# A change to a kernel

A Trainium2 kernel in raw Bass. Each change is traced through the code before it is run; then its result is given, and at the end why.

## The inputs

From the reference program:

~~~python
kernel_name = 'mk_recurrent_d4_jaxref_r8_752bb3'
~~~

The reference program's inputs, by name, type and shape:

~~~text
L0_attn_query: float32 [4, 1024, 128]
L0_attn_in_proj_w: float32 [384, 128]
L0_attn_out_proj_w: float32 [128, 128]
L0_ffn_W_r: float32 [128, 128]
L0_ffn_W_k: float32 [128, 128]
L0_ffn_W_v: float32 [128, 128]
L0_ffn_mu_r: float32 [128]
L0_ffn_mu_k: float32 [128]
L1_attn_Wq: float32 [128, 128]
L1_attn_bq: float32 [128]
L1_attn_Wk: float32 [128, 128]
L1_attn_bk: float32 [128]
L1_attn_Wv: float32 [128, 128]
L1_attn_bv: float32 [128]
L1_attn_Wo: float32 [128, 128]
L1_attn_bo: float32 [128]
L1_ffn_Wg: float32 [128, 8]
L1_ffn_bg: float32 [8]
L1_ffn_W1: float32 [8, 128, 256]
L1_ffn_b1: float32 [8, 256]
L1_ffn_W2: float32 [8, 256, 128]
L1_ffn_b2: float32 [8, 128]
L2_attn_Wq: float32 [128, 128]
L2_attn_bq: float32 [128]
L2_attn_Wk: float32 [128, 128]
L2_attn_bk: float32 [128]
L2_attn_Wv: float32 [128, 128]
L2_attn_bv: float32 [128]
L2_attn_Wo: float32 [128, 128]
L2_attn_bo: float32 [128]
L2_attn_W1: float32 [128, 512]
L2_attn_b1: float32 [512]
L2_attn_W2: float32 [512, 128]
L2_attn_b2: float32 [128]
L2_attn_g1: float32 [128]
L2_attn_beta1: float32 [128]
L2_attn_g2: float32 [128]
L2_attn_beta2: float32 [128]
L2_ffn_gate_w: float32 [128, 8]
L2_ffn_gate_b: float32 [8]
L2_ffn_w1: float32 [8, 128, 512]
L2_ffn_b1: float32 [8, 512]
L2_ffn_w2: float32 [8, 512, 128]
L2_ffn_b2: float32 [8, 128]
L3_attn_ln_w: float32 [128]
L3_attn_ln_b: float32 [128]
L3_attn_in_proj_w: float32 [644, 128]
L3_attn_conv_w: float32 [384, 4]
L3_attn_conv_b: float32 [384]
L3_attn_dt_bias: float32 [4]
L3_attn_A_log: float32 [4]
L3_attn_Dvec: float32 [4]
L3_attn_rms_w: float32 [256]
L3_attn_out_proj_w: float32 [128, 256]
L3_ffn_wqkv: float32 [2, 128, 1536]
L3_ffn_q_scale: float32 [2, 64]
L3_ffn_k_scale: float32 [2, 64]
L3_ffn_wo: float32 [2, 512, 128]
L3_ffn_ln_g: float32 [2, 128]
L3_ffn_ln_b: float32 [2, 128]
L3_ffn_w1: float32 [2, 128, 682]
L3_ffn_b1: float32 [2, 682]
L3_ffn_w2: float32 [2, 341, 128]
L3_ffn_b2: float32 [2, 128]
~~~

## The kernel

This version passes the check below. Parts that the changes do not touch are left out, as marked.

~~~python
from contextlib import ExitStack, contextmanager
import numpy as np
import concourse.bass as bass
from concourse import mybir
F32 = mybir.dt.float32
BF16 = mybir.dt.bfloat16
U32 = mybir.dt.uint32
ALU = mybir.AluOpType
ACT = mybir.ActivationFunctionType
AX = mybir.AxisListType
B, T, C = 4, 1024, 128
P = 128
NT = T // P
HALF = 512
NH, DH = 16, 8
GH = 4
# ... lines 17 to 129 left out
def local_tables():
    D, W = 64, 64
    half = np.arange(0, D, 2)
    fr = np.arange(T)[:, None] / 10000.0 ** (half / D)[None, :]
    sc = ((half + 0.4 * D) / (1.4 * D))[None, :] ** ((np.arange(T) - T // 2) / (W // 2))[:, None]
# ... lines 135 to 148 left out
        S = {n: sems.enter_context(self.nc.semaphore(f"{kind}_{n}_{self.n}")) for n in names}
        self.stale, before = self.stale_next, self.sems_before
# ... lines 151 to 167 left out
def weave(*streams):
    heads = [[next(s, None), s] for s in streams]
    while True:
# ... lines 171 to 173 left out
        first = min(left, key=lambda h: h[0])
        first[0] = next(first[1], None)
def load_constants(net):
    nc = net.nc
    with net.phase("load", ["landed", "done"]) as (S, blk), blk as block:
        @block.sync
        def _(sp):
            for dst, src in net.loads:
                sp.dma_start(dst, src).then_inc(S["landed"], 16)
            sp.wait_ge(S["landed"], 16 * len(net.loads))
        @block.vector
        def _(dve):
            dve.wait_ge(S["landed"], 16 * len(net.loads))
# ... lines 187 to 189 left out
def layer_norm(net, src, dst_tok=None, dst_ch=None, gamma=None, beta=None, load=None, settle=None):
    nc = net.nc
    with net.phase("ln", ["landed", "stat", "var", "std", "rstd", "norm", "turned"]) as (S, blk):
# ... lines 193 to 200 left out
        with blk as block:
            @block.sync
            def _(sp):
# ... lines 204 to 206 left out
                if load is not None:
                    sp.dma_start(src[:, :, :], load).then_inc(S["landed"], 16)
            @block.vector
            def _(dve):
                if load is not None:
                    dve.wait_ge(S["landed"], 16)
# ... lines 213 to 218 left out
                nc.vector.tensor_scalar(std[:, :], mv[:, :, 1], EPS, None, ALU.add).then_inc(S["var"], 1)
# ... lines 220 to 246 left out
def attention_memory(net):
    with ExitStack() as keep:
        def kept(name, shape, dt=F32):
            return keep.enter_context(net.nc.sbuf_tensor(f"{name}_{net.n}", shape, dt))
        net.qs = [kept(f"qs{i}", [P, 2, GH, HALF], BF16) for i in range(2)]
        net.ks = [kept(f"ks{i}", [P, GH, T], BF16) for i in range(2)]
        net.prob = kept("prob", [P, PROBS, GH, HALF])
        net.vst = kept("vst", [P, 2, NT, GH, 32])
        net.mhalf = kept("mhalf", [P, 2, GH, 4, 2])
        net.mrow = kept("mrow", [P, 2, GH * 4])
        net.neg = kept("neg", [GH * 4, 2, 3, P], BF16)
        net.nrest = kept("nrest", [GH * 4, P])
        net.osb = kept("osb", [P, 2, HALF])
        net.rec = kept("rec", [P, 4, GH])
        net.small = kept("ffn_small", [P, SMALL])
        yield
PROBS = 3
SMALL = 3720
def load_stack(net, sp, g, landed):
    for r in range(3):
        for i in range(2):
            sp.dma_start(net.qs[g % 2][24 * r:24 * r + 24, i, :, :],
                         net.q_scr[GH * g:GH * g + GH, :, :, i * HALF:(i + 1) * HALF].rearrange("h a d t -> (a d) h t")).then_inc(landed, 16)
        sp.dma_start(net.ks[g % 2][24 * r:24 * r + 24, :, :],
# ... lines 271 to 277 stand in the diff
        self.land = 17.0 if rope else 12.0
        flat = net.prob[:, :, :, :].rearrange("p b h c -> p (b h c)")
        self.part = [net.qs[1][:, :, :, :].rearrange("p i h c -> p (i h c)")[:, 0:3 * T].rearrange("p (a t) -> p a t", a=3),
                     net.ks[1][:, 0:3, :]]
        self.ta = flat[:, 0:2 * T].rearrange("p (u c) -> p u c", u=4)
        self.tb = flat[:, 2 * T:3 * T].rearrange("p (u c) -> p u c", u=2)
        self.rest = net.vst[:, :, :, :, :].rearrange("p b t h d -> p (b t h d)").rearrange("p (u c) -> p u c", u=4)
    def start(self, S, pa, pb, pv):
        self.S, self.pa, self.pb, self.pv = S, pa, pb, pv
    def tensor(self, pe):
        nc, S, w = self.net.nc, self.S, self.w
        for u, (m, c) in enumerate(self.units):
            yield 0.2 + 1.8 * u
            x = self.src_ch[:, c * HALF:(c + 1) * HALF]
            if u >= 2:
                pe.wait_ge(S["value"], u - 1)
# ... lines 294 to 296 left out
            last.then_inc(S["product"], 1)
        for t in range(NT):
# ... lines 299 to 302 left out
            if t % 4 == 3:
                last.then_inc(S["vmm"], 1)
    def vector(self, dve):
        net, nc, S, bias, bias_s = self.net, self.net.nc, self.S, self.bias, self.bias_s
        ta, tb, rest = self.ta, self.tb, self.rest
        for u, (m, c) in enumerate(self.units):
            cs = slice(c * HALF, (c + 1) * HALF)
            yield 2.0 + 1.9 * u
            dve.wait_ge(S["product"], u + 1)
            if self.rope:
                bq = 0.0 if bias is None else bias["qk"[m]]
                bs = 0.0 if bias_s is None else bias_s["qk"[m]]
                if u >= 2:
                    dve.wait_ge(S["sum"], u - 1)
                nc.vector.scalar_tensor_tensor(out=tb[:, u % 2, :], in0=self.pb[u % 2], scalar=bs, in1=net.rope_sin[:, cs],
                                               op0=ALU.add, op1=ALU.mult).then_inc(S["s"], 1)
                nc.vector.scalar_tensor_tensor(out=rest[:, u, :], in0=self.pa[u % 2], scalar=bq, in1=net.rope_cos[:, cs],
                                               op0=ALU.add, op1=ALU.mult).then_inc(S["value"], 1)
                dve.wait_ge(S["s"], u + 1)
                dve.wait_ge(S["value"], u + 1)
                nc.vector.tensor_tensor(ta[:, u, :], rest[:, u, :], tb[:, u % 2, :], ALU.add).then_inc(S["sum"], 1)
            else:
                nc.vector.tensor_scalar(ta[:, u, :], self.pa[u % 2], bias["qk"[m]], None, ALU.add).then_inc(S["value"], 1)
        for i in range(2):
            yield 10.5 + i
            dve.wait_ge(S["vmm"], i + 1)
            dst = net.v_tok[:, 4 * i:4 * i + 4, :]
            src = self.pv[i].rearrange("p (t c) -> p t c", t=4)
            if bias is None:
                nc.vector.tensor_copy(dst, src).then_inc(S["vout"], 1)
            else:
                nc.vector.tensor_tensor(dst, src, bias["v"].unsqueeze(1).broadcast_to([P, 4, C]), ALU.add).then_inc(S["vout"], 1)
    def scalar(self, act):
        nc, S, part = self.net.nc, self.S, self.part
        steps = sorted([(3.5 + 1.9 * u, 0, u) for u in range(4)] + [(6.3 + 1.9 * u, 1, u) for u in range(4)])
        for at, a, u in steps:
            m, c = self.units[u]
            cs = slice(c * HALF, (c + 1) * HALF)
            yield at
            if a == 0:
                act.wait_ge(S["sum" if self.rope else "value"], u + 1)
                nc.scalar.activation(part[m][:, 0, cs], self.ta[:, u, :], ACT.Copy).then_inc(S["p1"], 1)
# ... lines 345 to 350 stand in the diff
        nc.gpsimd.memset(net.ks[0][64:96, :, :].bitcast(U32), 0x3F803F80).then_inc(S["ones"], 1)
        pool.wait_ge(S["ones"], 1)
        steps = sorted([(4.7 + 1.9 * u, 0, u) for u in range(4)] + [(7.4 + 1.9 * u, 1, u) for u in range(4)])
        for at, a, u in steps:
            m, c = self.units[u]
            cs = slice(c * HALF, (c + 1) * HALF)
            yield at
            if a == 0:
                pool.wait_ge(S["p1"], u + 1)
                nc.gpsimd.tensor_tensor(self.rest[:, u, :], self.ta[:, u, :], part[m][:, 0, cs], ALU.subtract).then_inc(S["r1"], 1)
            else:
                pool.wait_ge(S["p2"], u + 1)
                nc.gpsimd.tensor_tensor(part[m][:, 2, cs], self.rest[:, u, :], part[m][:, 1, cs], ALU.subtract).then_inc(S["p3"], 1)
        yield self.land + 6.0
        pool.wait_ge(S["k_others"], 16 * 5)
# ... lines 366 to 374 stand in the diff
        for a in range(5):
            sp.dma_start(net.k_scr[0:GH, a], part[1][first, a % 3, :]).then_inc(S["k_first"], 16)
        sp.wait_ge(S["ones"], 1)
        sp.wait_ge(S["k_first"], 16 * 5)
# ... lines 379 to 393 stand in the diff
            sp.dma_start(net.q_scr[GH:NH, a], part[0][others, a, :]).then_inc(S["stored"], 16)
        sp.wait_ge(S["stored"], 16 * 3)
        sp.wait_ge(S["ones1"], 1)
        load_stack(net, sp, 1, S["stack1"])
class Clock:
    def __init__(self, marks):
        self.marks = marks
    def at(self, y):
        return y + sum(n for m, n in self.marks if m <= y)
    def inside(self, i, share):
        return self.marks[i][0] + sum(n for _, n in self.marks[:i]) + 0.99 * share * self.marks[i][1]
NEG = 5.0
def attention_layer(net, mode, scale, proj, ffn):
    nc = net.nc
    R = 9 * DH
# ... lines 409 to 413 left out
    def queries_of(kt):
        return {"full": (0, T), "causal": (kt * P, T), "band": (kt * P, min(kt + 3, NT) * P)}[mode]
    blocks, opens, closes = [], [], []
    for e, (g, hf) in enumerate(batches):
        opens.append(len(blocks))
        for kt in range(NT):
            lo, hi = queries_of(kt)
            q0, q1 = max(lo, hf * HALF), min(hi, (hf + 1) * HALF)
            if q0 < q1:
                blocks.append((e, kt, q0, q1))
        closes.append(len(blocks) - 1)
    pieces = []
    for b, (e, kt, q0, q1) in enumerate(blocks):
# ... lines 427 to 429 left out
    for e, (g, hf) in enumerate(batches):
        row = []
        for t in range(4 * hf, 4 * hf + 4):
            lo, hi = keys_of(t)
            for i, k0 in enumerate(range(lo, hi, HALF)):
# ... lines 435 to 437 left out
                row += [(t, k0, k1, h, n, i) for h in range(0, GH, n)]
        fills.append(row)
    fills_before = [sum(len(r) for r in fills[:e]) for e in range(NB + 1)]
    def score_masks(kt, q0, q1):
        lo = queries_of(kt)[0]
# ... lines 443 to 455 left out
    def block_cost(b):
        _, kt, q0, q1 = blocks[b]
        return 4 * ((q1 - q0) / 2400 + 0.05 * len(score_masks(kt, q0, q1))) + max(0.4, (q1 - q0) * 0.00195)
# ... lines 459 to 463 left out
    max_time = [sum(map(reduce_cost, r)) + 1.4 for r in fills] + [0.0]
    pe_time = [sum(block_cost(b) for b in range(opens[e], closes[e] + 1)) + sum(map(fill_cost, fills[e + 1] if e + 1 < NB else []))
# ... lines 466 to 471 left out
    for b, (e, *_) in enumerate(blocks):
        if b == opens[e]:
            spent, whole = 0.0, sum(block_cost(x) for x in range(opens[e], closes[e] + 1))
# ... lines 475 to 512 left out
    for i, (_, kind, e, _) in enumerate(side):
        if kind == "out":
            turned[e] = i + 1
    names = ["stored", "stack0", "stack1", "neg_landed", "mx_full", "mx_used", "combined", "neg", "neg_step", "scores", "exped", "summed",
             "o_copied", "v_ready", "v_init", "init", "recip"]
    with net.phase("att", names + proj.names + ffn.names) as (S, blk):
        net.stale_next = net.stale_next + ffn.used_up
        qs, ks, prob, vst, mhalf, mrow, neg, nrest, osb, rec = (net.qs, net.ks, net.prob, net.vst, net.mhalf, net.mrow, net.neg,
# ... lines 521 to 531 left out
        def transfers(sp):
            yield -2.0
            net.clear_previous(sp)
            for e, (g, hf) in enumerate(batches):
# ... lines 536 to 541 left out
                for a in range(3):
                    sp.dma_start(qs[g % 2][R + a:R + a + 1, hf, :, :], neg[:, hf, a, :]).then_inc(S["neg_landed"], 16)
                if hf == 0 and 1 <= g and g + 1 < NG:
                    yield clock.at(begin[e]) + 0.6
                    sp.wait_ge(S["scores"], GH * (closes[e - 1] + 1))
                    load_stack(net, sp, g + 1, stack[(g + 1) % 2])
            sp.wait_ge(S["neg_landed"], 48 * NB)
        def scores(pe):
            def values(b):
                e, kt, q0, q1 = blocks[b]
# ... lines 552 to 556 left out
                pe.wait_ge(S["exped"], GH * (b + 1))
# ... lines 558 to 562 left out
            for b, (e, kt, q0, q1) in enumerate(blocks):
                g, hf = batches[e]
                for h in range(GH):
# ... lines 566 to 569 left out
                    if u == 0:
                        pe.wait_ge(S["value"], 4)
                        pe.wait_ge(S["vout"], 2)
# ... lines 573 to 585 left out
        def maxima(pe):
            for i, (at, kind, e, n) in enumerate(side):
# ... lines 588 to 594 left out
                if kind == "fill":
                    t, k0, k1, h0, heads, _ = fills[e][n]
                    w = k1 - k0
                    if hf == 0 and n == 0:
                        if g == 0:
                            pe.wait_ge(S["first"], 16 * 6)
                            pe.wait_ge(S["vmm"], 2)
                        else:
                            pe.wait_ge(stack[g % 2], stacked(g))
                    if e == 1 and n == 0:
                        pe.wait_ge(S["second"], 16 * 3)
# ... lines 606 to 613 left out
                elif kind == "max":
                    pe.wait_ge(S["combined"], e + 1)
                    nc.tensor.transpose(bank[0:GH * 4, 0:P], mrow[:, hf, :], net.ident).then_inc(S["mx_full"], 1)
# ... lines 617 to 621 left out
        def exponentials(act):
            for b, (e, kt, q0, q1) in enumerate(blocks):
                for h in range(GH):
# ... lines 625 to 627 left out
                    if u == 0:
                        act.wait_ge(S["p3"], 4)
# ... lines 630 to 642 left out
        def reductions(dve):
# ... lines 644 to 646 left out
            small = outs = 0
            for i, (at, kind, e, n) in enumerate(side):
# ... lines 649 to 651 left out
                if kind == "fill":
                    t, k0, k1, h0, heads, part = fills[e][n]
# ... lines 654 to 659 left out
                elif kind == "max":
# ... lines 661 to 668 left out
                    dve.wait_ge(S["neg_step"], small + 1)
                    nc.vector.scalar_tensor_tensor(out=nrest[:, :], in0=m, scalar=-1.0, in1=neg[:, hf, 0, :],
                                                   op0=ALU.mult, op1=ALU.subtract).then_inc(S["neg_step"], 1)
                    dve.wait_ge(S["neg_step"], small + 2)
                    nc.vector.tensor_copy(neg[:, hf, 1, :], nrest[:, :]).then_inc(S["neg_step"], 1)
                    dve.wait_ge(S["neg_step"], small + 3)
# ... lines 675 to 678 left out
                else:
# ... lines 680 to 682 left out
                    nc.vector.reciprocal(rec[:, :, :], o[:, :, :, DH]).then_inc(S["recip"], 1)
# ... lines 684 to 688 left out
        def stationary_values(pool):
            yield max(proj.land, 14.0)
            pool.wait_ge(S["p3"], 4)
            nc.gpsimd.memset(vst[:, :, :, :, :], 0.0).then_inc(S["v_init"], 1)
            pool.wait_ge(S["v_init"], 1)
            nc.gpsimd.memset(vst[:, :, :, :, DH:DH + 1].rearrange("p b t h o -> p (b t h) o"), 1.0).then_inc(S["v_init"], 1)
            pool.wait_ge(S["v_init"], 2)
            for g in range(NG):
                yield clock.at(begin[2 * g - 2] + 3.0) if g >= 2 else max(proj.land, 14.0) + 1.0
                if g == 0:
                    pool.wait_ge(S["vout"], 2)
                if g >= 2:
                    pool.wait_ge(S["summed"], closes[2 * g - 3] + 1)
                nc.gpsimd.tensor_copy(vst[:, g % 2, :, :, 0:DH],
                                      net.v_tok[:, :, g * GH * DH:(g + 1) * GH * DH].rearrange(
                                          "p t (h d) -> p t h d", h=GH)).then_inc(S["v_ready"], 1)
# ... lines 705 to 720 left out
def linear_tok(net, src_tok, w, dst_tok, bias=None, plus=None):
    nc = net.nc
    with net.phase("lin", ["turned", "ch", "product", "added"]) as (S, blk):
# ... lines 724 to 726 left out
        with blk as block:
# ... lines 728 to 731 left out
            def _(pe):
# ... lines 733 to 736 left out
                for i in range(2):
# ... lines 738 to 741 left out
                    last.then_inc(S["product"], 1)
# ... lines 743 to 748 left out
            def _(dve):
                for i in range(2):
                    dve.wait_ge(S["product"], i + 1)
# ... lines 752 to 755 left out
                    else:
                        nc.vector.tensor_tensor(d, o, bias.unsqueeze(1).broadcast_to([P, 4, C]), ALU.add).then_inc(S["added"], 1)
                if plus is not None:
                    dve.wait_ge(S["added"], 2)
                    nc.vector.tensor_tensor(dst_tok[:, :, :], dst_tok[:, :, :], plus[:, :, :], ALU.add).then_inc(S["added"], 1)
def gate_update(net, g_tok):
    nc = net.nc
    with net.phase("gate", ["silu", "product", "sum"]) as (S, blk):
        act_g = net.tmp("act_g", [P, NT, C])
        with blk as block:
# ... lines 766 to 773 left out
            def _(dve):
                for i in range(2):
                    ts = slice(4 * i, 4 * i + 4)
                    dve.wait_ge(S["silu"], i + 1)
                    nc.vector.tensor_tensor(act_g[:, ts, :], act_g[:, ts, :], net.s_tok[:, ts, :], ALU.mult).then_inc(S["product"], 1)
                    dve.wait_ge(S["product"], i + 1)
                    nc.vector.tensor_tensor(net.x_tok[:, ts, :], net.x_tok[:, ts, :], act_g[:, ts, :], ALU.add).then_inc(S["sum"], 1)
class RwkvFfn:
# ... lines 782 to 784 left out
        self.net, self.out_tok, self.used_up = net, out_tok, []
# ... lines 786 to 792 left out
        self.S = S
    def transfers(self, sp):
        net, S = self.net, self.S
# ... lines 796 to 804 left out
    def vector(self, dve):
        net, nc, S, W = self.net, self.net.nc, self.S, self.net.W
# ... lines 807 to 812 left out
        for mix, mu, done in ((self.xk, "l0_mu_k", S["mix_k"]), (self.xr, "l0_mu_r", S["mix_r"])):
            for i in range(2):
                cs = slice(i * HALF, (i + 1) * HALF)
                nc.vector.scalar_tensor_tensor(out=mix[:, cs], in0=diff[:, cs], scalar=W(mu), in1=prev[:, cs],
                                               op0=ALU.mult, op1=ALU.add).then_inc(done, 1)
        for i in range(2):
            yield 15.0 + i
            cs = slice(i * HALF, (i + 1) * HALF)
# ... lines 821 to 829 left out
        nc, S = self.net.nc, self.S
# ... lines 831 to 839 left out
        nc, S, W = self.net.nc, self.S, self.net.W
# ... lines 841 to 882 left out
        net, S, E = self.net, self.S, self.E
# ... lines 884 to 889 left out
        S = self.S
        yield 2.0
        act.wait_ge(S["ff_soft"], 3)
        self.net.nc.scalar.activation(self.lg, self.lg, ACT.Exp, scale=1.0 / temp).then_inc(S["ff_exp"], 1)
    def route_vector(self, dve, gate_b):
        net, nc, S, E = self.net, self.net.nc, self.S, self.E
# ... lines 896 to 933 left out
        self.net, self.out_tok = net, out_tok
        self.used_up = [net.early["w_experts"]]
        self.units = [(e, c) for e in range(self.E) for c in range(2)]
        cut = Cut(net.small)
# ... lines 938 to 941 left out
        cut = Cut(net.stream, 4096)
# ... lines 943 to 949 left out
        self.S, self.clock = S, clock
# ... lines 951 to 955 left out
        net, S = self.net, self.S
# ... lines 957 to 963 left out
        net, nc, S, E = self.net, self.net.nc, self.S, self.E
# ... lines 965 to 967 left out
        per = lambda a: a.broadcast_to([P, NT, E])
# ... lines 969 to 1005 left out
        nc, S = self.net.nc, self.S
# ... lines 1007 to 1018 left out
        net, nc, S, W, E = self.net, self.net.nc, self.S, self.net.W, self.E
# ... lines 1020 to 1112 left out
        self.net, self.out_tok = net, out_tok
# ... lines 1114 to 1116 left out
        cut = Cut(net.small)
# ... lines 1118 to 1137 left out
        self.S, self.clock = S, clock
# ... lines 1139 to 1145 left out
        net, S = self.net, self.S
# ... lines 1147 to 1153 left out
        net, nc, S, E, CAP = self.net, self.net.nc, self.S, self.E, self.CAP
# ... lines 1155 to 1173 left out
        net, nc, S, E, CAP = self.net, self.net.nc, self.S, self.E, self.CAP
# ... lines 1175 to 1225 left out
        nc, S, CAP, FB = self.net.nc, self.S, self.CAP, self.FB
# ... lines 1227 to 1238 left out
        net, nc, S, W, E, CAP, FB = self.net, self.net.nc, self.S, self.net.W, self.E, self.CAP, self.FB
# ... lines 1240 to 1245 left out
        nc.tensor.matmul(self.bank[:, 0, tot:2 * tot], net.K("ones"), masks, start=True, stop=True).then_inc(S["ff_cum"], 1)
# ... lines 1247 to 1298 left out
def mamba(net, tables):
    nc, W = net.nc, net.W
    H, D, N = 4, 64, 64
    DI = H * D
    blocks = [(0, 128), (128, 128), (256, N), (320, N)]
    with ExitStack() as keep:
# ... lines 1305 to 1314 left out
        with net.phase("m_proj", ["zero", "pre", "padded", "conv", "silu", "turned", "tok", "zmm", "z", "dtmm", "step", "exp", "ln", "nega"]) as (S, blk):
# ... lines 1316 to 1339 left out
            with blk as block:
# ... lines 1341 to 1347 left out
                def _(pe):
                    def pre(j):
                        c0, m = blocks[j]
# ... lines 1351 to 1398 left out
                def _(dve):
                    dve.wait_ge(S["dtmm"], 1)
                    nc.vector.tensor_tensor(u[:, :, :], pdt[:, :, :], W("l3_dtb").unsqueeze(1).broadcast_to([P, NT, H]), ALU.add).then_inc(S["step"], 1)
# ... lines 1402 to 1404 left out
                    nc.vector.tensor_scalar(v[:, :, :], e[:, :, :], 1.0, None, ALU.add).then_inc(S["step"], 1)
# ... lines 1406 to 1422 left out
                    for j, (c0, m) in enumerate(blocks):
# ... lines 1424 to 1428 left out
                        nc.vector.tensor_scalar(dst, src[:, 0:T], cw[:, 0:1], W(f"l3_cb{j}"), ALU.mult, ALU.add).then_inc(S["conv"], 1)
                        for k in range(1, 4):
                            dve.wait_ge(S["conv"], 4 * j + k)
                            nc.vector.scalar_tensor_tensor(out=dst, in0=src[:, k:k + T], scalar=cw[:, k:k + 1], in1=dst,
                                                           op0=ALU.mult, op1=ALU.add).then_inc(S["conv"], 1)
                        if j >= 1:
                            to_tok(dve, j - 1)
        with net.phase("m_decay", ["cums", "step", "exp", "state0"]) as (S, blk):
# ... lines 1437 to 1445 left out
            with blk as block:
# ... lines 1447 to 1450 left out
                def _(pe):
                    flat = da[:, :, :].rearrange("p t h -> p (t h)")
                    nc.tensor.matmul(pcum[:, 0:NT * H], net.K("tri"), flat, start=True, stop=True)
                    nc.tensor.matmul(pcum[:, NT * H:2 * NT * H], net.K("ones"), flat, start=True, stop=True).then_inc(S["cums"], 1)
# ... lines 1455 to 1476 left out
        with net.phase("m_scan", ["skip", "skipped", "gated", "sq", "rows", "diff", "decay", "gmm", "mt", "intra", "inter", "smm", "scaled", "state", "part", "y"]) as (S, blk):
            ex = net.tmp("ex", [P, 2, H, P])
            mt = net.tmp("mt", [P, 2, H, P])
            part = net.tmp("part", [P, 2, DI])
# ... lines 1481 to 1486 left out
            with blk as block:
# ... lines 1488 to 1491 left out
                def _(pool):
                    for t in range(NT):
                        nc.gpsimd.tensor_tensor(x_tok[:, t, :].rearrange("p (h d) -> p h d", h=H), x_tok[:, t, :].rearrange("p (h d) -> p h d", h=H),
                                                W("l3_dv").unsqueeze(2).broadcast_to([P, H, D]), ALU.mult).then_inc(S["skip"], 1)
                        pool.wait_ge(S["skip"], t + 1)
                        pool.wait_ge(S["y"], t + 1)
                        nc.gpsimd.tensor_tensor(y_tok[:, t, :], y_tok[:, t, :], x_tok[:, t, :], ALU.add).then_inc(S["skipped"], 1)
# ... lines 1499 to 1532 left out
                def _(act):
                    def squares(t):
                        act.wait_ge(S["gated"], t + 1)
                        if t >= 2:
                            act.wait_ge(S["sq"], t - 1)
                        nc.scalar.activation(junk[:, t % 2, :], y_tok[:, t, :], ACT.Square, accum_out=ss[:, t:t + 1]).then_inc(S["sq"], 1)
# ... lines 1539 to 1546 left out
                def _(dve):
# ... lines 1548 to 1554 left out
                    def output(t):
                        dve.wait_ge(S["inter"], t + 1)
                        nc.vector.tensor_tensor(hd(part[:, t % 2, :]), hd(py[:, t % 2, DI:2 * DI]), ecum[:, t, :].unsqueeze(2).broadcast_to([P, H, D]),
                                                ALU.mult).then_inc(S["part"], 1)
                        dve.wait_ge(S["part"], t + 1)
                        nc.vector.tensor_tensor(y_tok[:, t, :], py[:, t % 2, 0:DI], part[:, t % 2, :], ALU.add).then_inc(S["y"], 1)
                    differences(0)
                    for t in range(NT):
# ... lines 1563 to 1572 left out
                        nc.vector.tensor_tensor(hd(sdec[:, :]), hd(state[:, (t + 1) % 2, :]), etot[0:N, t, :].unsqueeze(2).broadcast_to([N, H, D]),
# ... lines 1574 to 1578 left out
                        nc.vector.tensor_tensor(state[:, t % 2, :], pn[0:N, t % 2, 0:DI], sdec[:, :], ALU.add).then_inc(S["state"], 1)
# ... lines 1580 to 1582 left out
        with net.phase("m_out", ["step", "std", "normed", "turned", "ch", "mm", "done", "tabs"]) as (S, blk):
# ... lines 1584 to 1587 left out
            with blk as block:
# ... lines 1589 to 1594 left out
                def _(dve):
# ... lines 1596 to 1600 left out
                    step(nc.vector.tensor_scalar(ss[:, :], ss[:, :], 1.0 / DI, EPS, ALU.mult, ALU.add))
# ... lines 1602 to 1606 left out
                    for i in range(2):
                        dve.wait_ge(S["mm"], i + 1)
                        nc.vector.tensor_tensor(net.s_tok[:, 4 * i:4 * i + 4, :], po[:, i, :].rearrange("p (t c) -> p t c", t=4),
                                                net.xn_tok[:, 4 * i:4 * i + 4, :], ALU.add).then_inc(S["done"], 1)
# ... lines 1611 to 1632 left out
def shift_tokens(net, src, dst):
    nc = net.nc
    HC = C // 2
    with net.phase("shift", ["mm", "low", "high"]) as (S, blk):
        ps = net.psum("ps", [P, NT, HC])
        with blk as block:
# ... lines 1639 to 1642 left out
            def _(pe):
                for t in range(NT):
                    last = nc.tensor.matmul(ps[:, t, :], net.K("shift"), src[:, t, HC:C], start=True, stop=(t == 0))
                    if t > 0:
                        last = nc.tensor.matmul(ps[:, t, :], net.K("carry"), src[:, t - 1, HC:C], start=False, stop=True)
# ... lines 1648 to 1655 left out
def local_block(net, d):
    nc, W = net.nc, net.W
    H, D = 8, 64
    IN = H * D
    WINDOW = 64
    HID = 341
    hb = [(0, 128), (128, 128), (256, 85)]
    with ExitStack() as keep:
        def kept(name, shape):
            return keep.enter_context(nc.sbuf_tensor(f"{name}{d}", shape, F32))
        v_l = kept("lv", [P, NT, IN])
        qt = kept("lqt", [P, H // 2, T])
# ... lines 1668 to 1674 stand in the diff
            sq = net.tmp("sq", [P, 2, 2, HALF])
            rk = net.tmp("rk", [P, 2, 4 * 4])
            pab = net.psum("pab", [P, 2, 2, HALF])
            pv = net.psum("pv", [P, 2, IN])
            pss = net.psum("pss", [P, HALF])
            prk = net.psum("prk", [P, HALF])
            ch = net.xn_ch
            low, high = slice(0, C // 2), slice(C // 2, C)
# ... lines 1683 to 1716 stand in the diff
                            pe.wait_ge(S["kinv"], n // 2 + 1)
                            if n >= 2:
                                pe.wait_ge(S["unit"], 2 * (n // 2))
                            for t in range(4):
                                for b in range(4):
                                    last = nc.tensor.matmul(prk[32 * b:32 * b + 32, t * P:(t + 1) * P],
                                                            rk[:, n // 2 % 2, 4 * t + b:4 * t + b + 1].broadcast_to([P, 32]), net.ident,
                                                            start=True, stop=True)
                            last.then_inc(S["spread"], 1)
# ... lines 1726 to 1729 left out
                    pe.wait_ge(S["first"], 1)
                    for n, (m, g, i) in enumerate(pairs):
                        if n == 0 or i != pairs[n - 1][2]:
                            pe.wait_ge(S["ch_lo"], i + 1)
                            pe.wait_ge(S["ch_hi"], i + 1)
                        if n >= 2:
                            pe.wait_ge(S["prod"], 4 * (n - 1))
                            pe.wait_ge(S["sq"], 2 * (n - 1))
                        for s in range(2):
                            c0 = m * IN + (2 * g + s) * P
                            last = nc.tensor.matmul(pab[:, n % 2, s, :], W(f"l3_wqkv{d}")[:, c0:c0 + P], ch[:, i * HALF:(i + 1) * HALF],
# ... lines 1741 to 1747 left out
                        nc.tensor.matmul(pv[:, n % 2, :], ch[:, n * P:(n + 1) * P], W(f"l3_wqkv{d}")[:, 2 * IN:3 * IN], start=True,
                                         stop=True).then_inc(S["vmm"], 1)
                        if n >= 1:
                            sums(n - 1)
                        if n >= 2:
                            spread(n - 2)
                    spread(NT - 2)
                    sums(NT - 1)
                @block.scalar
                def _(act):
                    def norms(n):
                        if pairs[n][0] == 1:
                            act.wait_ge(S["sums"], n + 1)
                            if n >= 4:
                                act.wait_ge(S["spread"], n // 2 - 1)
                            nc.scalar.activation(rk[:, n // 2 % 2, :], pss[:, ksum:ksum + 16], ACT.Sqrt).then_inc(S["kstd"], 1)
                    for i in range(2):
                        act.wait_ge(S["turned"], i + 1)
                        nc.scalar.activation(ch[low, i * HALF:(i + 1) * HALF], pv[low, i, :], ACT.Copy).then_inc(S["ch_lo"], 1)
                    for n in range(NT):
                        act.wait_ge(S["qkmm"], n + 1)
                        if n >= 2:
                            act.wait_ge(S["sums"], n - 1)
                        for s in range(2):
                            nc.scalar.activation(sq[:, n % 2, s, :], pab[:, n % 2, s, :], ACT.Square).then_inc(S["sq"], 1)
                        if n >= 1:
# ... lines 1774 to 1781 stand in the diff
                        if pairs[n][0] == 1:
                            r = rk[:, n // 2 % 2, :]
                            dve.wait_ge(S["kstd"], n // 2 + 1)
                            nc.vector.tensor_scalar(r, r, 1e-12, None, ALU.max).then_inc(S["clamp"], 1)
                            dve.wait_ge(S["clamp"], n // 2 + 1)
                            nc.vector.reciprocal(r, r).then_inc(S["kinv"], 1)
                    def units(n):
                        if pairs[n][0] == 1:
                            dve.wait_ge(S["spread"], n // 2 + 1)
                            for s in range(2):
                                dve.wait_ge(S["rot"], 2 * n + s + 1)
                                nc.vector.tensor_tensor(o[:, n % 4, s, :], prk[:, :], o[:, n % 4, s, :], ALU.mult).then_inc(S["unit"], 1)
                    nc.vector.memset(ch[high, 0:1], 0.0).then_inc(S["first"], 1)
# ... lines 1795 to 1798 left out
                    for n, (m, g, i) in enumerate(pairs):
                        cos, sin = (net.tabs[:, 2 * m + k, i * HALF:(i + 1) * HALF] for k in range(2))
                        dve.wait_ge(S["qkmm"], n + 1)
                        if n >= 2:
                            dve.wait_ge(S["rot"], 2 * (n - 1))
                        if n >= 4:
                            dve.wait_ge(placed[n % 4], 128)
                        for s in range(2):
                            dve.wait_ge(S["sq"], 2 * n + s + 1)
# ... lines 1808 to 1810 left out
                                                               op1=ALU.mult).then_inc(S["prod"], 1)
                        if n >= 1:
                            inverses(n - 1)
                        if n >= 2:
                            units(n - 2)
                    units(NT - 2)
                    dve.wait_ge(S["qstd"], 1)
                    nc.vector.tensor_scalar(rq[:, :], rq[:, :], 1e-12, None, ALU.max).then_inc(S["small"], 1)
                    dve.wait_ge(S["small"], 1)
                    nc.vector.reciprocal(rq[:, :], rq[:, :]).then_inc(S["small"], 1)
# ... lines 1821 to 1826 stand in the diff
                                                    (ALU.subtract, ALU.add)[s]).then_inc(S["rot"], 1)
        with net.phase("l_att", ["zero", "s", "raw", "max", "exp", "exped", "tp", "copied", "o", "inv", "norm"]) as (S, blk):
            o_tok = kept("lo", [P, NT, IN])
            nm = net.tmp("nm", [P, 2, 4])
            pr = net.tmp("pr", [P, 2, 4, 2 * P])
            den = net.tmp("den", [P, 2, H])
            inv = net.tmp("inv", [P, H])
            ptr = net.tmp("ptr", [P, 2, 2, 2 * P])
            ps = net.psum("ps", [P, 2, 4, 2 * P])
# ... lines 1836 to 1840 left out
            def normalise(dve, t):
# ... lines 1842 to 1847 left out
                nc.vector.tensor_tensor(o_tok[:, t, :].rearrange("p (h d) -> p h d", h=H), po[:, t % 2, :].rearrange("p (h d) -> p h d", h=H),
                                        inv[:, :].unsqueeze(2).broadcast_to([P, H, D]), ALU.mult).then_inc(S["norm"], 1)
            with blk as block:
# ... lines 1851 to 1854 left out
                def _(pe):
                    def scores(u):
# ... lines 1857 to 1864 left out
                        for i in range(4):
                            h = 4 * g + i
                            b0 = D * (h % 2)
                            last = nc.tensor.matmul(ps[:, u % 2, at(i), lo:2 * P], qt[b0:b0 + D, h // 2, t * P:(t + 1) * P],
                                                    kt[b0:b0 + D, h // 2, k0:(t + 1) * P], start=False, stop=(i >= 2))
                        last.then_inc(S["s"], 1)
                    def turn(w):
                        u, half = divmod(w, 2)
# ... lines 1873 to 1880 left out
                    def weigh(w):
                        u, half = divmod(w, 2)
# ... lines 1883 to 1886 left out
                        first = 1 if t == 0 else 0
                        for c in range(2):
                            h = 4 * g + 2 * c + half
                            for s in range(first, 2):
                                last = nc.tensor.matmul(po[:, t % 2, h * D:(h + 1) * D], ptr[:, w % 2, c, s * P:(s + 1) * P],
                                                        v_l[:, t - 1 + s, h * D:(h + 1) * D], start=(s == first), stop=(s == 1))
# ... lines 1893 to 1904 left out
                def _(act):
                    for u, (t, g) in enumerate(units):
# ... lines 1907 to 1918 left out
                def _(dve):
# ... lines 1920 to 1929 left out
                    for u, (t, g) in enumerate(units):
# ... lines 1931 to 1941 left out
        with net.phase("l_wo", ["turned", "ch", "mm", "sum"]) as (S, blk):
# ... lines 1943 to 1945 left out
            with blk as block:
# ... lines 1947 to 1950 left out
                def _(pe):
# ... lines 1952 to 1958 left out
                    for t in range(NT):
# ... lines 1960 to 1962 left out
                        if t >= 2:
                            pe.wait_ge(S["sum"], t - 1)
# ... lines 1965 to 1976 left out
                def _(dve):
                    for t in range(NT):
                        dve.wait_ge(S["mm"], t + 1)
                        nc.vector.tensor_tensor(net.xn_tok[:, t, :], po[:, t % 2, 0:C], net.xn_tok[:, t, :], ALU.add).then_inc(S["sum"], 1)
    shift_tokens(net, net.xn_tok, net.ctx_tok)
    layer_norm(net, net.ctx_tok, None, net.in_ch, gamma=W(f"l3_lg{d}"), beta=W(f"l3_lb{d}"))
    units = [(c, j) for c in range(2) for j in range(3)]
    with net.phase("l_ffn", ["mm", "gelu", "hid", "outp", "biased", "sum"]) as (S, blk):
# ... lines 1985 to 1989 left out
        with blk as block:
# ... lines 1991 to 1994 left out
            def _(pe):
                for u, (c, j) in enumerate(units):
                    c0, m = hb[j]
# ... lines 1998 to 2001 left out
                    nc.tensor.matmul(pa[0:m, u % 2, :], W(f"l3_w1{d}")[:, c0:c0 + m], x, start=True, stop=True).then_inc(S["mm"], 1)
# ... lines 2003 to 2010 left out
            def _(act):
                for u, (c, j) in enumerate(units):
                    c0, m = hb[j]
# ... lines 2014 to 2018 left out
            def _(dve):
                nc.vector.tensor_tensor(net.xn_tok[:, :, :], net.xn_tok[:, :, :], W(f"l3_b2{d}").unsqueeze(1).broadcast_to([P, NT, C]),
                                        ALU.add).then_inc(S["biased"], 1)
                for u, (c, j) in enumerate(units):
                    c0, m = hb[j]
                    dve.wait_ge(S["gelu"], u + 1)
                    dve.wait_ge(S["mm"], u + 1)
                    nc.vector.scalar_tensor_tensor(out=h[0:m, j, c * HALF:(c + 1) * HALF], in0=pa[0:m, u % 2, :], scalar=W(f"l3_b1a{d}", 3, j)[0:m, :],
                                                   in1=gg[0:m, u % 2, :], op0=ALU.add, op1=ALU.mult).then_inc(S["hid"], 1)
                dve.wait_ge(S["biased"], 1)
                for c in range(2):
                    dve.wait_ge(S["outp"], c + 1)
                    nc.vector.tensor_tensor(net.xn_tok[:, 4 * c:4 * c + 4, :], po[:, c, :].rearrange("p (t c) -> p t c", t=4),
                                            net.xn_tok[:, 4 * c:4 * c + 4, :], ALU.add).then_inc(S["sum"], 1)
LAYERS = 4
def build(nc, x, out, packs, streams, consts, const_where, local):
    ctx = ExitStack()
    with ctx:
        net = Net(nc, ctx)
        resident = [net.sbuf(f"w{i}", [P, p.shape[1]]) for i, (p, _) in enumerate(packs)]
        net.streams = streams
        net.stream = net.sbuf("stream", [P, max(p.shape[1] for p, _ in streams)])
# ... lines 2041 to 2049 left out
        def K(name):
            o, n, r = const_where[name]
            return table[0:r, o:o + n]
        net.W, net.K = W, K
        net.loads = [(table[:, :], consts)] + [(b[:, :], p) for b, (p, _) in zip(resident, packs)]
        net.ident, net.rope_cos, net.rope_sin = K("ident"), K("rope_cos"), K("rope_sin")
        net.casts = []
# ... lines 2057 to 2061 left out
        net.ident_bf = exact_bf16("ident")
        net.later_qk, net.later_kq = exact_bf16("later_qk"), exact_bf16("later_kq")
        net.band_qk, net.band_kq = exact_bf16("band_qk"), exact_bf16("band_kq")
        net.local_qk = exact_bf16("local_qk")
        net.x_tok = net.sbuf("x_tok", [P, NT, C])
        net.xn_tok = net.sbuf("xn_tok", [P, NT, C])
        net.s_tok = net.sbuf("s_tok", [P, NT, C])
        net.g_tok = net.sbuf("g_tok", [P, NT, C])
        net.ctx_tok = net.sbuf("ctx_tok", [P, NT, C])
        net.v_tok = net.sbuf("v_tok", [P, NT, C])
        net.top = net.sbuf("top", [P, NT, 8])
        net.top_i = net.sbuf("top_i", [P, NT, 8])
        net.count = net.sbuf("count", [P, 8])
        net.xn_ch = net.sbuf("xn_ch", [P, T])
        net.in_ch = net.sbuf("in_ch", [P, T])
        net.q_scr = nc.dram_tensor("q_scr", [NH, 3, DH, T], BF16, kind="Internal").ap()
        net.k_scr = nc.dram_tensor("k_scr", [NH, 5, DH, T], BF16, kind="Internal").ap()
        net.y_scr = nc.dram_tensor("y_scr", [T, C], F32, kind="Internal").ap()
# ... lines 2080 to 2129 left out
def kernel(**inputs):
# ... lines 2131 to 2134 left out
    def feed(name, a):
        arrays[name] = np.ascontiguousarray(a)
        return nc.dram_tensor(name, arrays[name].shape, mybir.dt.from_np(arrays[name].dtype), kind="ExternalInput").ap()
# ... lines 2138 to 2153 left out
~~~

## The check

Each version is built for the chip and then run in the instruction-level simulator with its race detector on. The run must end, and the outputs must be finite and agree with the reference within bounds. A version can fail by a data race, a semaphore race, a deadlock, NaN or inf, wrong values, a read of memory that it has not written, or a refusal by the build. The simulator fills memory that was never written with NaN and refuses most reads of bytes that still belong to an earlier tile.

## Change 1, to the kernel above

~~~diff
--- before.py
+++ after.py
@@ -271,7 +271,7 @@
                      net.k_scr[GH * g:GH * g + GH, r:r + 3].rearrange("h a d t -> (a d) h t")).then_inc(landed, 16)
 STACKED = 16 * (6 + 3)
 class Projection:
-    names = ["product", "s", "value", "sum", "p1", "r1", "p2", "p3", "vmm", "vout", "ones", "k_first", "q_first", "first", "second", "k_others", "ones1"]
+    names = ["product", "s", "value", "sum", "p1", "r1", "p2", "p3", "vmm", "vout", "ones", "k_first", "q_first", "q_second", "first", "second", "k_others", "ones1"]
     def __init__(self, net, src_ch, w, bias=None, bias_s=None, rope=False):
         self.net, self.src_ch, self.w, self.bias, self.bias_s, self.rope = net, src_ch, w, bias, bias_s, rope
         self.units = [(m, c) for m in (1, 0) for c in range(2)]
@@ -345,6 +345,8 @@
             else:
                 act.wait_ge(S["r1"], u + 1)
                 nc.scalar.activation(part[m][:, 1, cs], self.rest[:, u, :], ACT.Copy).then_inc(S["p2"], 1)
+        yield 12.2
+        self.queries(act, 0)
     def gpsimd(self, pool):
         net, nc, S, part = self.net, self.net.nc, self.S, self.part
         yield -1.0
@@ -366,9 +368,20 @@
         pool.wait_ge(S["v_ready"], 2)
         nc.gpsimd.memset(net.ks[1][64:96, :, :].bitcast(U32), 0x3F803F80).then_inc(S["ones1"], 1)
         pool.wait_ge(S["ones1"], 1)
+    def queries(self, queue, i):
+        net, S = self.net, self.S
+        cs = slice(i * HALF, (i + 1) * HALF)
+        stored, landed = S[("q_first", "q_second")[i]], S[("first", "second")[i]]
+        queue.wait_ge(S["p3"], 3 + i)
+        for a in range(3):
+            queue.dma_start(net.q_scr[0:GH, a, :, cs], self.part[0][0:GH * DH, a, cs]).then_inc(stored, 16)
+        queue.wait_ge(stored, 48)
+        for r in range(3):
+            queue.dma_start(net.qs[0][24 * r:24 * r + 24, i, :, :],
+                            net.q_scr[0:GH, :, :, cs].rearrange("h a d t -> (a d) h t")).then_inc(landed, 16)
     def transfers(self, sp):
         net, S, part = self.net, self.S, self.part
-        ks, qs = net.ks[0], net.qs[0]
+        ks = net.ks[0]
         first, others = slice(0, GH * DH), slice(GH * DH, C)
         yield -1.0
         sp.wait_ge(S["p3"], 2)
@@ -379,15 +392,7 @@
         for r in range(3):
             sp.dma_start(ks[24 * r:24 * r + 24, :, :],
                          net.k_scr[0:GH, r:r + 3].rearrange("h a d t -> (a d) h t")).then_inc(S["first"], 16)
-        for i in range(2):
-            cs = slice(i * HALF, (i + 1) * HALF)
-            sp.wait_ge(S["p3"], 3 + i)
-            for a in range(3):
-                sp.dma_start(net.q_scr[0:GH, a, :, cs], part[0][first, a, cs]).then_inc(S["q_first"], 16)
-            sp.wait_ge(S["q_first"], 48 * (i + 1))
-            for r in range(3):
-                sp.dma_start(qs[24 * r:24 * r + 24, i, :, :],
-                             net.q_scr[0:GH, :, :, cs].rearrange("h a d t -> (a d) h t")).then_inc(S[("first", "second")[i]], 16)
+        self.queries(sp, 1)
         for a in range(5):
             sp.dma_start(net.k_scr[GH:NH, a], part[1][others, a % 3, :]).then_inc(S["k_others"], 16)
         for a in range(3):
@@ -1668,7 +1673,7 @@
         kt = kept("lkt", [P, H // 2, T])
         rq = kept("lrq", [P, NT * H])
         with net.phase("l_qkv", ["turned", "first", "ch_lo", "ch_hi", "qkmm", "vmm", "sq", "v", "sums", "kstd", "qstd", "prod", "rot", "clamp",
-                                 "kinv", "spread", "unit", "placed0", "placed1", "placed2", "placed3", "small"]) as (S, blk):
+                                 "kinv", "spread", "unit", "placed0", "placed1", "placed2", "placed3", "small", "both"]) as (S, blk):
             pairs = [(m, g, i) for i in range(2) for g in range(2) for m in (1, 0)]
             o = net.tmp("o", [P, 4, 2, HALF])
             x = net.tmp("x", [P, 2, 2, HALF])
@@ -1683,34 +1688,37 @@
             placed = [S[f"placed{k}"] for k in range(4)]
             scale = [W(f"l3_qs{d}"), W(f"l3_ks{d}")]
             ksum = NT * H
+            def finished(queue, n, s):
+                if pairs[n][0] == 1:
+                    queue.wait_ge(S["unit"], 2 * (n // 2) + s + 1)
+                else:
+                    queue.wait_ge(S["rot"], 2 * n + s + 1)
+            def place(queue, n, s, b):
+                m, g, i = pairs[n]
+                e, j = divmod(b, 2)
+                queue.dma_start((qt, kt)[m][D * e + 32 * s:D * e + 32 * s + 32, 2 * g + j, i * HALF:(i + 1) * HALF],
+                                o[32 * b:32 * b + 32, n % 4, s, :]).then_inc(placed[n % 4], 16)
             with blk as block:
                 @block.sync
                 def _(sp):
                     net.clear_previous(sp)
-                    for n, (m, g, i) in enumerate(pairs):
-                        for s in range(2):
-                            if m == 1:
-                                sp.wait_ge(S["unit"], 2 * (n // 2) + s + 1)
-                            else:
-                                sp.wait_ge(S["rot"], 2 * n + s + 1)
-                            for b in range(4):
-                                e, j = divmod(b, 2)
-                                sp.dma_start((qt, kt)[m][D * e + 32 * s:D * e + 32 * s + 32, 2 * g + j, i * HALF:(i + 1) * HALF],
-                                             o[32 * b:32 * b + 32, n % 4, s, :]).then_inc(placed[n % 4], 16)
+                    for n in range(NT):
+                        finished(sp, n, 0)
+                        for b in range(4):
+                            place(sp, n, 0, b)
                     for k in range(4):
                         sp.wait_ge(placed[k], 128 * 2)
                 @block.tensor
                 def _(pe):
                     def sums(n):
                         m, g, i = pairs[n]
-                        pe.wait_ge(S["sq"], 2 * n + 2)
+                        pe.wait_ge(S["both"], n + 1)
                         if n >= 1:
                             pe.wait_ge(S["kstd"], (n + 1) // 2)
                         for t in range(4):
                             c0 = ksum + 4 * t if m == 1 else (4 * i + t) * H + 4 * g
-                            for s in range(2):
-                                last = nc.tensor.matmul(pss[:, c0:c0 + 4], sq[:, n % 2, s, t * P:(t + 1) * P], net.K("ones32")[:, 0:P:32],
-                                                        start=(s == 0), stop=(s == 1))
+                            last = nc.tensor.matmul(pss[:, c0:c0 + 4], sq[:, n % 2, 0, t * P:(t + 1) * P], net.K("ones32")[:, 0:P:32],
+                                                    start=True, stop=True)
                         last.then_inc(S["sums"], 1)
                     def spread(n):
                         if pairs[n][0] == 1:
@@ -1774,8 +1782,16 @@
                             norms(n - 1)
                         act.wait_ge(S["vmm"], n + 1)
                         nc.scalar.activation(v_l[:, n, :], pv[:, n % 2, :], ACT.Copy).then_inc(S["v"], 1)
+                        if n >= 2:
+                            finished(act, n - 2, 1)
+                            for b in range(4):
+                                place(act, n - 2, 1, b)
                     act.wait_ge(S["sums"], NT)
                     nc.scalar.activation(rq[:, :], pss[:, 0:NT * H], ACT.Sqrt).then_inc(S["qstd"], 1)
+                    for n in (NT - 2, NT - 1):
+                        finished(act, n, 1)
+                        for b in range(4):
+                            place(act, n, 1, b)
                 @block.vector
                 def _(dve):
                     def inverses(n):
@@ -1821,6 +1837,8 @@
                 @block.gpsimd
                 def _(pool):
                     for n in range(NT):
+                        pool.wait_ge(S["sq"], 2 * n + 2)
+                        nc.gpsimd.tensor_tensor(sq[:, n % 2, 0, :], sq[:, n % 2, 0, :], sq[:, n % 2, 1, :], ALU.add).then_inc(S["both"], 1)
                         for s in range(2):
                             pool.wait_ge(S["prod"], 4 * n + s + 3)
                             nc.gpsimd.tensor_tensor(o[:, n % 4, s, :], o[:, n % 4, s, :], x[:, n % 2, s, :],
~~~

### Trace

**Step 1. The hunks in order.**
- Projection names: `q_second` is added.
- `Projection.scalar`: after its steps, `yield 12.2` and `self.queries(act, 0)`.
- New method `queries(queue, i)`: waits `p3`, stores three planes of `part[0]` to `q_scr`, waits 48 on `q_first` or `q_second`, and loads `qs[0]` with increments on `first` or `second`.
- `transfers`: the two-trip loop over query halves goes, and `self.queries(sp, 1)` stands in its place.
- `l_qkv` names: `both` is added.
- `finished` and `place`: SP now places s=0 and the scalar queue places s=1.
- `sums`: one matmul per t, gated by `both`.
- Scalar engine: placements of n-2 in the loop, and of 6 and 7 after it.
- Pool: an in-place add of the two `sq` halves, which increments `both`.

**Step 2. Counts on the query semaphores.** `q_first` gets 3 increments of 16 from the scalar queue alone, and the wait is 48. `q_second` gets the same from SP. `first` gets three from SP (`ks`) and three from the scalar queue, and the tensor engine waits `16 * 6`, the whole total, so no subset can meet it. `second` gets 48 and `16 * 3` is awaited. Both names exist through `proj.names`. The counts hold.

**Step 3. Can the scalar queue stall itself?** The last split step is 6.3 + 5.7 = 12.0, so `queries` at 12.2 follows all `p2` increments. It needs `p3` at 3, from Pool's step for u=2, which needs `p2` at 3. That is already issued. The first exponential waits `p3` at 4; its yield time is left out, so its place relative to 12.2 cannot be read. No stall shows in the printed lines.

**Step 4. Waits lost with the removed loop.** The old SP stream waited `q_first` at 48 and then 96, and `p3` at 3 and 4. The new SP stream waits `p3` at 4 and `q_second` at 48. SP no longer waits on `q_first` at all. What did that wait guard later on SP?

`part[0]` is `net.qs[1]...[:, 0:3 * T]`. The stores by `queries(act, 0)` read `part[0][0:32, a, 0:512]`, which are bytes of `qs[1]` on partitions 0 to 31. In elements per partition these are 0–511, 1024–1535 and 2048–2559.

At the end of `transfers`, `load_stack(net, sp, 1, S["stack1"])` writes `net.qs[1][24 * r:24 * r + 24, i, :, :]`: partitions 0 to 71, and for both i all 2 × 4 × 512 = 4096 elements. This covers every byte the scalar queue's stores read. The question is whether those reads are ordered before this write.

**Step 5. What SP has waited for before that load.** `transfers` has one `yield -1.0` and no later one, so the whole body is issued in one run. Its waits are `p3` 2, `ones` 1, `k_first` 80, `p3` 4, `q_second` 48, `stored` 48 and `ones1` 1. Each can be followed back:
- `p3` 4 comes from Pool after `p2` 4, which the scalar engine issues at 12.0, before `queries(act, 0)`. It says nothing about DMAs issued afterwards.
- `q_second` and `stored` count SP's own DMAs.
- `ones1` is Pool's memset after `k_others` 80 and `v_ready` 2. `k_others` counts SP's DMAs. `v_ready` comes from `stationary_values`, whose first two groups wait on `p3` 4, `v_init` and `vout` 2.
- `vout` comes from the vector engine after `vmm`, a tensor-engine increment on the value projection. No printed wait in that chain names `q_first` or `first`.

**Step 6. Might another SP stream supply the order?** The batch-0 transfer of `neg` depends on maxima, and maxima wait `first` at 96, which would imply that the stores landed. The generator `transfers` of the attention yields -2.0 first for `clear_previous`; whatever follows sits after a later yield, or else it would wait on a result that needs SP's own `ks` loads. The projection's stream runs to its end at -1.0, so no batch-0 wait precedes the stack-1 load. Pool work of the feed-forward classes is left out, and a hidden wait on a later scalar instruction could add an edge; nothing printed shows one.

**Step 7. Does the DMA hardware order it?** The scalar queue and SP have separate rings on the same engines. The Trainium skill's page on DMA states that two DMAs are not ordered by sharing an engine or a queue and that the completion semaphore is the ordering available. Here only the scalar engine waits for `q_first`. The read of `part[0]` by the scalar queue and the write to `qs[1]` by SP are therefore unordered. If the scalar queue is late, its stores read stack-1 query rows.

**Step 8. The key side of the same load.** `load_stack` also writes `ks[1]`, which is `part[1]`. Its DMA readers are `k_first` (awaited by SP) and `k_others` (awaited by Pool before `ones1`). Those stay ordered.

**Step 9. The `sq` sum on Pool.** For n=0 Pool waits `sq` 2, adds, and raises `both` to 1; `sums(0)` waits 1. For n=2 the scalar engine waits `sums` 1 before rewriting slot 0, and that follows the add. At n=7 `both` is 8. All operands are SBUF, legal for Pool. One matmul with `start=True, stop=True` over the sum of squares equals the former pair up to rounding.

**Step 10. Placements.** Slot k gets four DMAs from SP and four from the scalar queue per round, 128, then 256. The second round's DMAs need `rot` of n+4, which follows the vector engine's `placed` wait at 128, so the wait counts one round only. SP's final wait of 256 covers both queues.

**Step 11. Deadlock in the scalar loop.** At n=2 the scalar engine waits `unit` 2. That needs `spread` 1, from the tensor engine's trip 2 after `sums(1)`, which needs `both` 2 and `kstd` 1; the latter was issued at scalar trip 1. Vector trip 2 needs `sq` 5 and 6, already issued. At n=4 the vector engine waits `placed[0]` 128, whose scalar half was issued at trip 2. At n=3 `rot` 4 comes from Pool trip 1. The tail for 6 and 7 follows `sums` 8, with `spread(6)` issued before it. It drains.

**Step 12. Weighing.** The local block holds. The attention projection drops SP's wait for the first query half while its later load overwrites the source of those stores. That unordered pair exists whatever the timing, unless a left-out stream happens to order it. The forecast is a data race on `qs[1]`.

Verdict before the run: it fails with a data race (chance of passing: 17 in 100).

### Result

The version failed with a data race.

~~~text
RaceCondition: Single-core race (core 0)
WRITE(qs1_2) without proper synchronization with prior op READ(qs1_2) that updates att_q_first_3 to 16, but this WRITE only waited on att_q_first_3 >= 0. Both are SDMA packets (numbered per (queue, engine) ring, over the whole run, in the order their producers registered them): prior is packets on HWDGE queue of Activation (qActDynamicHW) engines 0,1,2,3 (#0 on engine 0); current is packets on HWDGE queue of SP (qSPDynamicHW) engines 0,1,2,3,4,5,6,7,8,9,10,11 (#27 on engine 0): different DMA queues, and nothing but a waited semaphore orders packets across queues. Remedy: wait the earlier DMA's [cut]
Prior Instruction I-1792 : ACT DMACopy wait:S[att_p3_3]>=3 out=[dt.bfloat16@q_scr_set:[[24576, 4], [1024, 8], [1, 512]]] in=[dt.bfloat16@qs1_2_set:[[4096, 32], [1, 1], [1, 512]]] queue=qActDynamicHW mode=Copy oob_is_err=True cce_op=AluOpType.bypass single_packet=False ant_dge_precooked=False  update:S[att_q_first_3]+=16
Current Instruction I-233 :  SP DMACopy wait:S[att_ones1_3]>=1 out=[dt.bfloat16@qs1_2_set:[[4096, 24], [512, 4], [1, 512]]] in=[dt.bfloat16@q_scr_set+98304:[[1024, 24], [24576, 4], [1, 512]]] queue=qSPDynamicHW mode=Copy oob_is_err=True cce_op=AluOpType.bypass single_packet=False ant_dge_precooked=True  update:S[att_stack1_3]+=16
~~~

## Trying a fix

Steps 4 to 7 found it: the prior READ of qs1_2, I-1792 on Activation, is a `part[0]` store counted by att_q_first_3; the WRITE, SP's I-233, is the stack-1 load. The message is cut at its remedy. SP needs `q_first` at 48 before `load_stack`.

~~~diff
--- before.py
+++ after.py
@@ -400,4 +400,5 @@
         sp.wait_ge(S["stored"], 16 * 3)
         sp.wait_ge(S["ones1"], 1)
+        sp.wait_ge(S["q_first"], 48)
         load_stack(net, sp, 1, S["stack1"])
 class Clock:
~~~

All three scalar-queue stores add 16 each, so 48 means that every read of `part[0]` is over before SP writes `qs[1]`. The risk is a cycle through left-out scalar work. SP already waited for `p3` at 4, which needs the scalar split at 12.0, so only work between 12.0 and 12.2 could newly block it. A second fault in the local block stays possible, though its printed counts balance. Chance of passing: 90 in 100.

The patched version passed the check.

The run confirms that the pair is ordered and that the added wait does not deadlock in the simulator; the patched version was not run on a chip. "every read of `part[0]`" is too wide: 48 covers the scalar queue's stores, and `q_second` and `stored` cover SP's. The patch cures the fault. Pool could instead wait `q_first` at 48 before the `ones1` memset, for which SP waits; that form was not run.

## Why change 1 failed

Before the change SP issued both halves' stores and waited `sp.wait_ge(S["q_first"], 48 * (i + 1))`, so their reads were over before `load_stack`. The deciding rule, from the Trainium skill's DMA page, is that only a waited completion semaphore orders DMAs on different HWDGE queues.

A chip could be harmed: a late store would copy rows of stack 1 into `q_scr`, giving wrong scores; not run.

The trace in hindsight. The forecast of the trace was right. Step 4 decided it by listing the waits that left SP and matching the bytes of `part[0]` with `qs[1]`; steps 5 and 7 closed the other routes.

Step 3 left the order of the first exponential open, and step 6 inferred from the unprinted body after `yield -2.0` that no batch-0 wait precedes the load. The race report bears out that no such wait orders the pair. The patched version, which differs by one wait, shows under the simulator that the `sq` sum, the placements and the scalar loop of steps 9 to 11 hold, and that step 3's order does not stall.

To carry over. When DMAs move from one issuing queue to another, list the semaphore waits that leave the old queue with them. Then check all later work that those waits ordered, on that queue or behind a semaphore that it raises, which overwrites the moved DMAs' source or touches their destination, including through an aliasing view. Each such access needs an order after the moved DMAs, such as a wait on their completion semaphore, direct or through another engine's wait.
